# A change to a kernel

A Trainium2 kernel in raw Bass. Each change is traced through the code before it is run; then its result is given, and at the end why.

## The inputs

From the reference program:

~~~python
kernel_name = 'mk_gnn_preln_d2_gnn_r64_d02b62'
~~~

The reference program's inputs, by name, type and shape:

~~~text
x: float32 [50000, 128]
src: int32 [25000]
dst: int32 [25000]
edge_attr_128: float32 [25000, 128]
L0_gnn_W_pre: float32 [128, 256]
L0_gnn_b_pre: float32 [128]
L0_gnn_W_post: float32 [128, 1664]
L0_gnn_b_post: float32 [128]
L0_gnn_W_lin: float32 [128, 128]
L0_gnn_b_lin: float32 [128]
L1_gnn_W1: float32 [256, 256]
L1_gnn_b1: float32 [256]
L1_gnn_W2: float32 [256, 128]
L1_gnn_b2: float32 [128]
~~~

## The kernel

This version passes the check below. Parts that the changes do not touch are left out, as marked.

~~~python
import math
import concourse.bass as bass
from concourse import mybir
ALU = mybir.AluOpType
ACT = mybir.ActivationFunctionType
F32 = mybir.dt.float32
BF16 = mybir.dt.bfloat16
F32R = mybir.dt.float32r
I32 = mybir.dt.int32
P = 128
TILES = 4
CHUNK = P * TILES
LN_EPS = 1e-5
STD_EPS = 1e-5
FAR = 1 << 20
RESET = -3.0e38
AGGS = 4
SCALERS = 3
MX, MN, ME, SD = range(AGGS)
def build(nc, x, src, dst, edge_attr, w_pre, b_pre, w_post, b_post, w_lin, b_lin, w1, b1, w2, b2, out):
    N, F = x.shape
    E = src.shape[0]
    HID = w1.shape[1]
    assert F == P and HID == 2 * P and N >= CHUNK and N < FAR
    NODE_CHUNKS = -(-N // CHUNK)
    EDGE_CHUNKS = -(-E // CHUNK)
    ROWS = 2 * EDGE_CHUNKS
    RW = 2 * P
# ... lines 29 to 33 left out
    keepm_row = nc.dram_tensor("keepm_row", [ROWS * RW], F32, kind="Internal").ap()
    reset_row = nc.dram_tensor("reset_row", [ROWS * RW], BF16, kind="Internal").ap()
    lift_row = nc.dram_tensor("lift_row", [ROWS * RW], BF16, kind="Internal").ap()
    inv_row = nc.dram_tensor("inv_row", [ROWS * RW], F32, kind="Internal").ap()
    table = nc.dram_tensor("table", [N, 2 * P], F32, kind="Internal").ap()
# ... lines 39 to 41 left out
    bank = [nc.alloc_psum_tensor(f"bank{i}", [P, CHUNK], F32) for i in range(8)]
    comb_blocks = [((b - 1) // AGGS, (b - 1) % AGGS,
                    bank[1 + b // 4][:, b % 4 * P:(b % 4 + 1) * P] if b < 12 else bank[0][:, 3 * P:4 * P])
                   for b in range(1, 1 + AGGS * SCALERS)]
    sems = {}
    def sem(name):
        if name not in sems:
            sems[name] = nc.alloc_semaphore(name)
        return sems[name]
    ident = sb("ident", [P, P])
# ... lines 52 to 55 left out
    part_sum = sb("part_sum", [P, SCALERS, P])
    ws_t = sb("ws_t", [P, P])
    wd_t = sb("wd_t", [P, P])
    comb_x = sb("comb_x", [P, P])
    comb_hi = sb("comb_hi", [P, AGGS, SCALERS, P], F32R)
    comb_lo = sb("comb_lo", [P, AGGS, SCALERS, P], F32R)
    comb_sd = sb("comb_sd", [P, SCALERS, P])
    w1_hi = sb("w1_hi", [P, HID], F32R)
    w1_lo = sb("w1_lo", [P, HID], F32R)
    w2_sb = sb("w2_sb", [P, 2, P])
    w1_attr = sb("w1_attr", [P, HID])
# ... lines 67 to 73 left out
    acc_seed = sb("acc_seed", [P, SCALERS * P])
    b_pre_wide = sb("b_pre_wide", [P, P])
    lone_const = sb("lone_const", [P, TILES, P])
    lone_std = sb("lone_std", [P, SCALERS, P])
# ... lines 78 to 80 left out
    dst_i = hd_flat[:, 0:RW + 2].bitcast(I32)
    dst_f = hd_flat[:, RW + 2:2 * RW + 4]
    src_i = hd_flat[:, 2 * RW + 4:3 * RW + 4].bitcast(I32)
    runs = sb("runs", [P, 5, 2, CHUNK])
    work = runs[:, 0:4].rearrange("p q b (n w) -> p (q b n) w", w=RW)
    pos_i = work[:, 15, :].bitcast(I32)
    first = work[:, 0, :]
    final = work[:, 1, :]
    pos1 = work[:, 2, :]
# ... lines 90 to 93 left out
    row_carry = sb("row_carry", [1, P])
    carry_col = sb("carry_col", [P, 1])
    count = work[:, 6, :]
    inv_count = sb("inv_count", [P, RW])
    keepm_sb = sb("keepm_sb", [P, RW])
    keep_sb = sb("keep_sb", [P, RW], BF16)
    reset_sb = sb("reset_sb", [P, RW], BF16)
    lift_sb = sb("lift_sb", [P, RW], BF16)
    far_sb = work[:, 7, :]
    far_diff = work[:, 8, :]
    far_pick = work[:, 9, :]
    to_turn = work[:, 10:15, :]
    index = sb("index", [P, 3, ROWS, 2], I32)
    scale = sb("scale", [P, 3, ROWS, 2])
# ... lines 108 to 128 left out
    nx = sb("nx", [P, 4, TILES, P])
    xdc = sb("xdc", [P, 2, TILES, P])
    nxc = xdc
# ... lines 132 to 143 left out
    w1_sb = run_attr.rearrange("p b (k h) -> p (b k) h", h=HID)[:, 0:2, :]
# ... lines 145 to 151 left out
    x1 = nx[:, 0:2]
    off2 = nx[:, 2]
# ... lines 154 to 165 left out
    N_LO, N_HI, N_LOOP = -6, NODE_CHUNKS + 3, 6
    N_LOOPS = (NODE_CHUNKS - 7 - N_LOOP) // NU
# ... lines 168 to 170 left out
    def run_passes(eng, node_step, edge_step, first_step=N_LO, edge_loop=True):
        for k in range(first_step, N_LOOP):
            node_step(k, 0)
        with eng.Fori(0, N_LOOPS) as i:
            for u in range(NU):
                node_step(N_LOOP + u, i)
        for k in range(N_LOOP + N_LOOPS * NU, N_HI):
            node_step(k, 0)
            if E_LO <= k - N_HI + 1 < 0:
                edge_step(k - N_HI + 1, 0)
        if not edge_loop:
            for k in range(0, E_HI):
                edge_step(k, 0)
            return
        for k in range(0, E_LOOP):
            edge_step(k, 0)
        with eng.Fori(0, E_LOOPS) as i:
            for u in range(EU):
                edge_step(E_LOOP + u, i)
        for k in range(E_LOOP + E_LOOPS * EU, E_HI):
            edge_step(k, 0)
    def node(c):
        return 0 <= c < NODE_CHUNKS
    def edge(c):
        return 0 <= c < EDGE_CHUNKS
    def node_rows(ap, c, i):
        base = min(c * CHUNK, N - CHUNK) + i * (NU * CHUNK)
        return ap[bass.ds(base, CHUNK), :].rearrange("(p j) f -> p j f", j=TILES)
# ... lines 199 to 204 stand in the diff
            sp.dma_start(dst_i[0:1, 1:RW + 2], bass.AP(tensor=d, offset=0, ap=[[RW + 1, 1], [1, RW + 1]])).then_inc(e, 16)
            sp.dma_start(dst_i[1:FULL_ROWS, :],
                         bass.AP(tensor=d, offset=RW - 1, ap=[[RW, FULL_ROWS - 1], [1, RW + 2]])).then_inc(e, 16)
            sp.dma_start(dst_i[FULL_ROWS:ROWS, 0:REST + 1],
                         bass.AP(tensor=d, offset=FULL_ROWS * RW - 1, ap=[[REST + 1, 1], [1, REST + 1]])).then_inc(e, 16)
# ... lines 210 to 215 stand in the diff
            sp.dma_start(w2_sb[:], w2.rearrange("(k p) h -> p k h", p=P)).then_inc(w, 16)
            for j in range(TILES):
                sp.dma_start(b2_all[:, j, :], b2.rearrange("(a f) -> a f", a=1).to_broadcast([P, P])).then_inc(w, 16)
            r = sem("rows_out")
# ... lines 220 to 227 left out
            def node_step(k, i):
                if k == 0:
                    sp.wait_ge(sem("masks_done"), 1)
                    sp.dma_start(keep_row.rearrange("(r w) -> r w", w=RW), keep_sb[0:ROWS, :]).then_inc(r, 16)
                    sp.dma_start(keepm_row.rearrange("(r w) -> r w", w=RW), keepm_sb[0:ROWS, :]).then_inc(r, 16)
                    sp.dma_start(reset_row.rearrange("(r w) -> r w", w=RW), reset_sb[0:ROWS, :]).then_inc(r, 16)
                    sp.dma_start(lift_row.rearrange("(r w) -> r w", w=RW), lift_sb[0:ROWS, :]).then_inc(r, 16)
                    sp.dma_start(inv_row.rearrange("(r w) -> r w", w=RW), inv_count[0:ROWS, :]).then_inc(r, 16)
                first = N_LOOP + N_LOOPS * NU
                if first <= k < first + 4:
                    if k == first:
# ... lines 239 to 245 stand in the diff
                        sp.wait_ge(sem("n_norm1_pool"), c - 3 + NU * i)
                        sp.wait_ge(sem("n_xc"), c - 3 + NU * i)
                    sp.dma_start(nx[:, c % 4], node_rows(x, c, i)).then_inc(sem(f"n_in{c % 4}"), 16)
                c = k
                if node(c):
                    sp.wait_ge(sem("n_norm1"), c + 1 + NU * i)
                    sp.wait_ge(sem("n_norm1_act"), c + 1 + NU * i)
                    sp.wait_ge(sem("n_norm1_pool"), c + 1 + NU * i)
                    sp.wait_ge(sem("n_x1"), c + 1 + NU * i)
                    if c == NODE_CHUNKS - 1:
                        sp.wait_ge(sem(f"n_tabled{(c - 1) % 4}"), 16 * ((c - 1) // 4 + 1))
                    sp.dma_start(node_rows(table, c, i), rows[:, c % 4]).then_inc(sem(f"n_tabled{c % 4}"), 16)
                c = k - 3
                if node(c):
                    sp.wait_ge(sem("n_out"), c + 1 + NU * i)
                    if c == NODE_CHUNKS - 1:
                        sp.wait_ge(sem(f"n_stored{(c - 1) % 2}"), 16 * ((c - 1) // 2 + 1))
                    sp.dma_start(node_rows(out, c, i), nout[:, c % 2]).then_inc(sem(f"n_stored{c % 2}"), 16)
            def edge_step(k, i):
# ... lines 265 to 289 left out
            run_passes(sp, node_step, edge_step)
        @block.gpsimd
        def _(pool):
            fixed = sem("ident_ready")
            pool.memset(ident[:], 0.0).then_inc(sem("ident_zero"), 1)
            pool.iota(pos_i, pattern=[[1, RW]], base=1, channel_multiplier=RW).then_inc(sem("pos_ready"), 1)
# ... lines 296 to 302 stand in the diff
                    pool.wait_ge(sem("n_x1"), c + 1 + NU * i)
                    if c >= 4:
                        pool.wait_ge(sem("n_out"), c - 3 + NU * i)
                    if c == 0:
                        pool.wait_ge(sem("weights_in"), 16 * 7)
                    pool.tensor_tensor(nx1b[:, c % 4], nx1[:, c % 4], b2_all[:], ALU.add).then_inc(sem("n_x1b"), 1)
                c = k + 2
                if node(c):
                    pool.wait_ge(sem(f"n_in{c % 4}"), 16 * (c // 4 + 1) + 16 * i)
                    if c >= 2:
                        pool.wait_ge(sem("n_x1"), c - 1 + NU * i)
                    pool.wait_ge(sem("n_rs1"), c + 1 + NU * i)
# ... lines 315 to 325 stand in the diff
                if c >= 1:
                    pool.wait_ge(sem(f"e_paused{n}"), c)
                pool.memset(pause_go[:, n:n + 1], 0.0).then_inc(sem(f"e_paused{n}"), 1)
            def column(which, c, j):
                return index[:, which, 2 * c + j // 2, j % 2:j % 2 + 1]
            def gather_tile(c, j):
                s = c % 4
                for which, to, of in ((0, hs, table_halves), (1, rows, table)):
                    pool.indirect_dma_start(
                        out=to[:, s, j, :], out_offset=None, in_=of,
# ... lines 336 to 358 left out
            def scatter(c):
# ... lines 360 to 363 left out
                for j in range(TILES):
                    if j == 2:
                        go(5, c, None, 0)
                    pool.indirect_dma_start(
                        out=out, out_offset=bass.IndirectOffsetOnAxis(ap=column(2, c, j), axis=0),
                        in_=eout[:, c % 2, j, :], in_offset=None,
                        bounds_check=N - 1, oob_is_err=False).then_inc(sem(f"e_scattered{c % 4}"), 16)
            def edge_step(k, i):
# ... lines 372 to 375 left out
            run_passes(pool, node_step, edge_step, edge_loop=False)
# ... lines 377 to 379 left out
        def _(pe):
            pe.wait_ge(sem("ident_ready"), 1)
            pe.wait_ge(sem("turn_in"), 16 * 2)
            pe.transpose(bank[0][:, 0:P], w_lin_sb[:], ident[:])
            pe.transpose(bank[0][:, P:2 * P], w_pre_sb[:, 0:P], ident[:])
            pe.transpose(bank[0][:, 2 * P:3 * P], w_pre_sb[:, P:2 * P], ident[:]).then_inc(sem("weights_turned"), 1)
# ... lines 386 to 388 left out
            for s, a, block_psum in comb_blocks:
                b = 1 + s * AGGS + a
                mm = pe.matmul(block_psum, w_post_sb[:, b * P:(b + 1) * P], w_lin_t[:], start=True, stop=True)
            mm.then_inc(sem("comb_ready"), 1)
            for s in range(SCALERS):
                for a in (MX, MN, ME):
                    b = 1 + s * AGGS + a
                    mm = pe.matmul(bank[5][:, (1 + s) * P:(2 + s) * P], w_post_sb[:, b * P:(b + 1) * P], w_lin_t[:],
                                   start=(a == MX), stop=(a == ME))
            mm.then_inc(sem("part_sum_psum"), 1)
# ... lines 399 to 422 stand in the diff
                if node(c):
                    pe.wait_ge(sem("n_norm1"), c + 1 + NU * i)
                    pe.wait_ge(sem("n_norm1_act"), c + 1 + NU * i)
# ... lines 426 to 428 left out
                    for j in range(TILES):
                        mm = pe.transpose(bank[0][:, j * P:(j + 1) * P], nh[:, c % 4, j, :], ident[:])
                    mm.then_inc(sem("n_turn1"), 1)
                c = k - 1
                if node(c):
# ... lines 434 to 436 left out
                    for j in range(TILES):
                        mm = pe.transpose(bank[2][:, j * P:(j + 1) * P], nh2[:, c % 2, j, :], ident[:])
                    mm.then_inc(sem("n_turn2"), 1)
                c = k - 3
                if node(c):
# ... lines 442 to 444 left out
                    for j in range(TILES):
                        for m in range(2):
                            mm = pe.matmul(bank[5][:, j * P:(j + 1) * P], nut[:, c % 2, m, j * P:(j + 1) * P], w2_sb[:, m, :],
                                           start=(m == 0), stop=(m == 1))
                    mm.then_inc(sem("n_out_psum"), 1)
                c = k + 1
                if node(c):
# ... lines 452 to 454 left out
                    for j in range(TILES):
                        mm = pe.matmul(bank[1][:, j * P:(j + 1) * P], nht[:, c % 2, j * P:(j + 1) * P], comb_x[:],
                                       start=True, stop=True)
                    mm.then_inc(sem("n_y_psum"), 1)
                c = k - 2
                if node(c):
                    pe.wait_ge(sem("n_h2l"), c + 1 + NU * i)
                    if c == 0:
                        pe.wait_ge(sem("seed_ready"), 2)
                        pe.wait_ge(sem("turned_out"), 4)
                        pe.wait_ge(sem("w1_ready"), 1)
                        pe.wait_ge(sem("weights_in"), 16 * 7)
                    for m in range(2):
# ... lines 468 to 470 left out
                        pe.matmul(bank[6 + m][:], w1_lo[:, cols], nh2t[:, c % 2, :], start=True, stop=False)
                        pe.matmul(bank[6 + m][:], w1_hi[:, cols], nh2t[:, c % 2, :], start=False, stop=False)
                        pe.matmul(bank[6 + m][:], w1_hi[:, cols], nh2l[:, c % 2, :], start=False, stop=True).then_inc(sem("n_u_psum"), 1)
            def layer0(c, j, i):
# ... lines 475 to 477 left out
                for a in (MX, MN, ME, SD):
                    hi, lo = agg_hi[:, c % 2, a, cols], agg_lo[:, c % 2, a, cols]
                    w_hi, w_lo = (w[:, a].rearrange("p s f -> p (s f)") for w in (comb_hi, comb_lo))
                    if j == 0:
                        pe.wait_ge(sem(f"e_hi{a}"), c + 1 + EU * i)
                    pe.matmul(acc[:, 0:SCALERS * P], hi, w_lo, start=False, stop=False, skip_group_check=True)
                    pe.matmul(acc[:, 0:SCALERS * P], hi, w_hi, start=False, stop=False, skip_group_check=True)
                    if j == 0:
                        pe.wait_ge(sem(f"e_lo{a}"), c + 1 + EU * i)
                    mm = pe.matmul(acc[:, 0:SCALERS * P], lo, w_hi, start=False, stop=(a == SD), skip_group_check=True)
                mm.then_inc(sem("e_layer0"), 1)
            def open_sums():
                pe.wait_ge(sem("n_out"), NODE_CHUNKS)
                pe.wait_ge(sem("n_ut"), 2 * NODE_CHUNKS)
                for acc in (bank[5], bank[6]):
                    mm = pe.matmul(acc[:, 0:SCALERS * P], ident[:], comb_sd[:].rearrange("p s f -> p (s f)"),
                                   start=True, stop=True, skip_group_check=True)
                mm.then_inc(sem("e_sums_open"), 1)
            def turn_sender(c, i):
# ... lines 497 to 501 left out
                for j in range(TILES):
                    mm = pe.transpose(bank[0][:, j * P:(j + 1) * P], hs[:, c % 4, j, :], ident[:])
                mm.then_inc(sem("e_turned_s"), 1)
            def turn_receiver(c, i):
# ... lines 506 to 512 left out
                for j in range(TILES):
                    mm = pe.transpose(bank[1][:, j * P:(j + 1) * P], hd[:, c % 4, j, :], ident[:])
                mm.then_inc(sem("e_turned_d"), 1)
            def turn_attr(c, i):
# ... lines 517 to 521 left out
                for j in range(TILES):
                    mm = pe.transpose(bank[2][:, j * P:(j + 1) * P], attr[:, c % 2, j, :], ident[:])
                mm.then_inc(sem("e_turned_attr"), 1)
# ... lines 525 to 534 left out
            def turn_normed(c, i, last):
                pe.wait_ge(sem("e_norm2"), c + 1 + EU * i)
                if last and c >= 1:
                    pe.wait_ge(sem("e_h2l"), c + EU * i)
                if not last:
                    pe.wait_ge(sem("e_hst"), c + 4 + EU * i)
                for j in range(TILES):
                    mm = pe.transpose(bank[0][:, j * P:(j + 1) * P], h2[:, c % 2, j, :], ident[:])
                mm.then_inc(sem("e_turned2"), 1)
            def hidden(m, b, c, i):
# ... lines 545 to 553 left out
                pe.matmul(bank[b][:], w1_attr[:, cols], run_attr[:, c % 2, :], start=True, stop=False)
                pe.matmul(bank[b][:], w1_lo[:, cols], h2t[:, c % 2, :], start=False, stop=False)
                pe.matmul(bank[b][:], w1_hi[:, cols], h2t[:, c % 2, :], start=False, stop=False)
                pe.wait_ge(sem("e_h2l"), c + 1 + EU * i)
                pe.matmul(bank[b][:], w1_hi[:, cols], h2l[:, c % 2, :], start=False,
                          stop=True).then_inc(sem("e_u_psum"), 1)
            def outputs(c, i):
                pe.wait_ge(sem("e_ut"), 2 * (c + 1) + 2 * EU * i)
                pe.wait_ge(sem("e_b2"), c + 1 + EU * i)
                for j in range(TILES):
                    for m in range(2):
                        mm = pe.matmul(bank[7][:, j * P:(j + 1) * P], ut[:, c % 2, m, j * P:(j + 1) * P], w2_sb[:, m, :],
                                       start=False, stop=(m == 1), skip_group_check=True)
                mm.then_inc(sem("e_out_psum"), 1)
            def edge_step(k, i):
# ... lines 569 to 587 left out
                if behind:
                    hidden(0, 7, k - 1, i)
                    hidden(1, 1, k - 1, i)
                if have:
# ... lines 592 to 598 stand in the diff
            act.dma_start(w_lin_sb[:], w_lin).then_inc(t, 16)
            act.dma_start(w_pre_sb[:], w_pre).then_inc(t, 16)
            act.dma_start(w_post_sb, w_post).then_inc(sem("post_in"), 16)
            with nc.allow_non_contiguous_dma(reason="a bias as one value per partition"):
# ... lines 603 to 618 stand in the diff
                    act.wait_ge(sem("n_mv2"), c + 1 + NU * i)
                    if c >= 2:
                        act.wait_ge(sem("n_rs2"), c - 1 + NU * i)
                    act.activation(nsd2[:, c % 2, :], nmv2[:, c % 2, :, 1], ACT.Sqrt, bias=eps_col[:]).then_inc(sem("n_sd2"), 1)
                c = k + 1
                if node(c):
# ... lines 625 to 629 left out
                if node(c):
# ... lines 631 to 635 left out
                if node(c):
# ... lines 637 to 639 left out
                    act.activation(nsd1[:, c % 2, :], nmv1[:, c % 4, :, 1], ACT.Sqrt, bias=eps_col[:]).then_inc(sem("n_sd1"), 1)
                c = k
                if node(c):
# ... lines 643 to 646 left out
                    for j in range(TILES):
                        last = act.activation(nh2[:, b, j, :], nx1[:, c % 4, j, :], ACT.Identity,
                                              scale=nrs2[:, b, j:j + 1], bias=nms2[:, b, j:j + 1])
                    last.then_inc(sem("n_norm2"), 1)
                c = k + 2
                if node(c):
# ... lines 653 to 656 left out
                    act.activation(nh[:, c % 4, 1, :], nx[:, c % 4, 1, :], ACT.Identity,
                                   scale=nrs1[:, c % 4, 1:2], bias=nms1[:, c % 4, :]).then_inc(sem("n_norm1_act"), 1)
                c = k - 2
                if node(c):
                    for m in range(2):
# ... lines 662 to 664 left out
                        act.activation(nut[:, c % 2, m, :], bank[6 + m][:], ACT.Relu, bias=b1_col[:, m:m + 1]).then_inc(sem("n_ut"), 1)
            def squares(c, i):
# ... lines 667 to 670 left out
                else:
                    act.wait_ge(sem("n_xc"), NODE_CHUNKS)
                    act.wait_ge(sem("n_norm1"), NODE_CHUNKS)
                    act.wait_ge(sem("n_norm1_pool"), NODE_CHUNKS)
                for j in range(TILES):
                    last = act.activation(off2[:, j, :], x1[:, b, j, :], ACT.Square, bias=neg2[:, b, j:j + 1],
                                          accum_out=sq2[:, b, j:j + 1])
                last.then_inc(sem("e_sq2"), 1)
            def spread(c, i):
# ... lines 680 to 682 left out
                act.activation(sd2[:, c % 2, :], sq2[:, c % 2, :], ACT.Sqrt, bias=eps_col[:], scale=1.0 / P).then_inc(sem("e_sd2"), 1)
# ... lines 684 to 695 left out
            def normalise(c, i):
# ... lines 697 to 700 left out
                for j in range(TILES):
                    last = act.activation(h2[:, b, j, :], x1[:, b, j, :], ACT.Identity,
                                          scale=rs2[:, b, j:j + 1], bias=ms2[:, b, j:j + 1])
                last.then_inc(sem("e_norm2"), 1)
# ... lines 705 to 714 left out
            def high_part(a, made, rows, c, i):
# ... lines 716 to 718 left out
                act.activation(agg_hi[:, c % 2, a, :], rows, ACT.Copy).then_inc(sem(f"e_hi{a}"), 1)
# ... lines 720 to 724 left out
            def hidden(m, b, c, i):
# ... lines 726 to 728 left out
                act.activation(ut[:, c % 2, m, :], bank[b][:], ACT.Relu, bias=b1_col[:, m:m + 1]).then_inc(sem("e_ut"), 1)
            def seed(c, j, i):
# ... lines 731 to 736 left out
                act.activation(bank[5 + j % 2][:, 0:SCALERS * P], acc_seed[:], ACT.Copy).then_inc(sem("e_seeded"), 1)
            def scale_attr(c, i):
# ... lines 739 to 741 left out
                for j in range(TILES):
                    last = act.activation(attr[:, c % 2, j, :], attr[:, c % 2, j, :], ACT.Copy,
                                          scale=factor[:, c % 4, 2, j:j + 1])
                last.then_inc(sem("e_attr_scaled"), 1)
            def out_bias(c, i):
                act.wait_ge(sem("e_ut"), 2 * c + 1 + 2 * EU * i)
                act.activation(bank[7][:], b2_all[:].rearrange("p j f -> p (j f)"), ACT.Copy).then_inc(sem("e_b2"), 1)
# ... lines 749 to 751 left out
            def deviation(c, i):
                act.wait_ge(sem("e_var_pos"), c + 1 + EU * i)
                act.activation(var[:], var[:], ACT.Sqrt, bias=eps_col[:]).then_inc(sem("e_std"), 1)
            def edge_step(k, i):
# ... lines 756 to 789 left out
                if ahead:
                    deviation(k + 1, i)
                    high_part(SD, "e_std", var[:], k + 1, i)
                if edge(k + 2):
                    message_squared(k + 2, i)
# ... lines 795 to 801 stand in the diff
            done = [0]
            def after(ins):
                ins.then_inc(chain, 1)
                done[0] += 1
                dve.wait_ge(chain, done[0])
            dve.memset(dst_i, FAR)
            dve.memset(src_i, 0).then_inc(sem("pad_written"), 1)
            dve.memset(eps_col[:], LN_EPS).then_inc(sem("eps_ready"), 1)
            log2 = math.log(2.0)
            for s, v in enumerate((1.0, log2, 1.0 / log2)):
                last = dve.memset(lone_std[:, s, :], math.sqrt(STD_EPS) * v)
            last.then_inc(sem("lone_std_ready"), 1)
            R = slice(0, ROWS)
            dve.wait_ge(sem("weights_turned"), 1)
# ... lines 816 to 839 stand in the diff
                    dve.wait_ge(sem(f"n_in{s}"), 16 * (c // 4 + 1) + 16 * i)
                    for j in range(TILES):
                        last = dve.bn_stats(nbn1[:, b, j, :], nx[:, s, j, :])
                    last.then_inc(sem("n_bn1"), 1)
                if node(k):
# ... lines 845 to 848 left out
                    dve.reciprocal(nrs2[:, b, :], nsd2[:, b, :]).then_inc(sem("n_rs2"), 1)
                if node(k + 3):
                    dve.wait_ge(sem("n_bn1"), k + 4 + NU * i)
                if node(k + 2):
                    c = k + 2
                    dve.wait_ge(sem("n_rs1"), c + 1 + NU * i)
                    dve.scalar_tensor_tensor(nms1[:, c % 4, :], nmv1[:, c % 4, 1, 0:1], -1.0, nrs1[:, c % 4, 1:2],
                                             ALU.mult, ALU.mult).then_inc(sem("n_ms1"), 1)
                if node(k + 3):
                    c, b = k + 3, (k + 3) % 2
                    for j in range(TILES):
                        last = dve.bn_aggr(nmv1[:, c % 4, j, :], nbn1[:, b, j, :])
                    last.then_inc(sem("n_mv1"), 1)
                if node(k + 2):
# ... lines 863 to 866 left out
                    dve.tensor_scalar(nh[:, c % 4, 0, :], nx[:, c % 4, 0, :], nmv1[:, c % 4, 0, 0:1], nrs1[:, c % 4, 0:1],
                                      ALU.subtract, ALU.mult).then_inc(sem("n_norm1"), 1)
                if node(k):
                    b = k % 2
                    dve.wait_ge(sem("n_rs2"), k + 1 + NU * i)
                    dve.scalar_tensor_tensor(nms2[:, b, :], nmv2[:, b, :, 0], -1.0, nrs2[:, b, :],
                                             ALU.mult, ALU.mult).then_inc(sem("n_ms2"), 1)
                if node(k - 1):
# ... lines 875 to 878 left out
                    dve.scalar_tensor_tensor(nh2l[:, c % 2, :], bank[2][:], 0.0, nh2t[:, c % 2, :],
                                             ALU.max, ALU.subtract).then_inc(sem("n_h2l"), 1)
                if node(k - 3):
# ... lines 882 to 886 left out
                    dve.tensor_tensor(nout[:, b], bank[5][:].rearrange("p (j f) -> p j f", j=TILES), nx1b[:, c % 4],
                                      ALU.add).then_inc(sem("n_out"), 1)
                if node(k + 1):
                    c, b = k + 1, (k + 1) % 2
                    dve.wait_ge(sem("n_y_psum"), c + 1 + NU * i)
                    dve.wait_ge(sem("n_xc"), c + 1 + NU * i)
# ... lines 893 to 895 left out
                    dve.tensor_tensor(nx1[:, c % 4], bank[1][:].rearrange("p (j f) -> p j f", j=TILES), nxc[:, b],
                                      ALU.add).then_inc(sem("n_x1"), 1)
                    dve.wait_ge(sem("n_x1"), c + 1 + NU * i)
                    for j in range(TILES):
                        last = dve.bn_stats(nbn2[:, b, j, :], nx1[:, c % 4, j, :])
                    last.then_inc(sem("n_bn2"), 1)
                if node(k + 3):
                    c, b = k + 3, (k + 3) % 2
                    dve.wait_ge(sem("n_sd1"), c + 1 + NU * i)
                    dve.reciprocal(nrs1[:, c % 4, :], nsd1[:, b, :]).then_inc(sem("n_rs1"), 1)
                if node(k + 1):
                    c, b = k + 1, (k + 1) % 2
                    dve.wait_ge(sem("n_bn2"), c + 1 + NU * i)
                    dve.memset(stats_go[:], 0.0)
# ... lines 910 to 918 stand in the diff
                                   ALU.max, ALU.max).then_inc(sem("row_carry_ready"), 1)
# ... lines 920 to 934 stand in the diff
            dve.wait_ge(sem("const_ready"), 1)
            dve.wait_ge(sem("const_psum"), 2)
# ... lines 937 to 955 stand in the diff
                    sem("turned_out"), 1)
                dve.tensor_copy(scale[:, 0:3:2, :, h], turned[:, 3 * ROWS:5 * ROWS].rearrange("p (n r) -> p n r", r=ROWS)).then_inc(
                    sem("turned_out"), 1)
            dve.wait_ge(sem("turned_out"), 4)
            dve.reciprocal(scale[:, 1], scale[:, 0]).then_inc(sem("turned_out"), 1)
# ... lines 961 to 968 left out
            def mix_amp(c, j, i):
# ... lines 970 to 974 left out
                dve.scalar_tensor_tensor(part[:, j % 2, :], acc[:, P:2 * P], factor[:, c % 4, 0, j:j + 1],
                                         xd[:, c % 4, j, :], ALU.mult, ALU.add).then_inc(sem("e_part"), 1)
            def mix_att(c, j, i):
                acc = bank[5 + j % 2]
                dve.wait_ge(sem("e_part"), TILES * c + j + 1 + TILES * EU * i)
                dve.scalar_tensor_tensor(part2[:, j % 2, :], acc[:, 2 * P:3 * P], factor[:, c % 4, 1, j:j + 1],
                                         part[:, j % 2, :], ALU.mult, ALU.add).then_inc(sem("e_part2"), 1)
            def mix_plain(c, j, i):
# ... lines 983 to 987 left out
                if j == 0 and c < 2:
                    dve.wait_ge(sem("n_xc"), NODE_CHUNKS)
                    dve.wait_ge(sem("n_norm1_act"), NODE_CHUNKS)
                    dve.wait_ge(sem("n_norm1_pool"), NODE_CHUNKS)
                dve.scalar_tensor_tensor(x1[:, c % 2, j, :], acc[:, 0:P], 1.0, part2[:, j % 2, :], ALU.mult, ALU.add,
                                         accum_out=sum2[:, c % 2, j:j + 1]).then_inc(sem("e_mixed"), 1)
            def low_part(a, rows, c, i):
# ... lines 995 to 997 left out
                dve.tensor_tensor(agg_lo[:, c % 2, a, :], rows, agg_hi[:, c % 2, a, :],
                                  ALU.subtract).then_inc(sem(f"e_lo{a}"), 1)
            def outputs(c, i):
# ... lines 1001 to 1007 left out
                dve.tensor_tensor(eout[:, b], bank[7][:].rearrange("p (j f) -> p j f", j=TILES), x1[:, b],
                                  ALU.add).then_inc(sem("e_out"), 1)
            def factors(c, i):
# ... lines 1011 to 1014 left out
                dve.reciprocal(rs2[:, b, :], sd2[:, b, :]).then_inc(sem("e_rs2"), 1)
                dve.wait_ge(sem("e_rs2"), c + 1 + EU * i)
                dve.scalar_tensor_tensor(ms2[:, b, :], neg2[:, b, :], 1.0, rs2[:, b, :],
                                         ALU.mult, ALU.mult).then_inc(sem("e_ms2"), 1)
            def normed_low(c, i):
# ... lines 1020 to 1022 left out
                dve.scalar_tensor_tensor(h2l[:, c % 2, :], bank[0][:], 0.0, h2t[:, c % 2, :],
                                         ALU.max, ALU.subtract).then_inc(sem("e_h2l"), 1)
            end = slice(CHUNK - 1, CHUNK)
            def scan_attr(c, i):
# ... lines 1027 to 1033 left out
                dve.tensor_tensor_scan(run_attr[:, b, :], keepm[:, s, :], bank[2][:], run_attr[:, 1 - b, end] if c else 0.0,
                                       ALU.mult, ALU.add).then_inc(sem("e_attr_run"), 1)
            def scan_max(c, i):
# ... lines 1037 to 1045 left out
                dve.tensor_tensor_scan(run_max[:, b, :], reset[:, s, :], bank[3 + c % 2][:],
                                       run_max[:, 1 - b, end] if c else 0.0, ALU.add, ALU.max).then_inc(sem("e_max"), 1)
            def scan_min(c, i):
# ... lines 1049 to 1057 left out
                dve.tensor_tensor_scan(run_min[:, b, :], lift[:, s, :], bank[3 + c % 2][:],
                                       run_min[:, 1 - b, end] if c else 0.0, ALU.add, ALU.min).then_inc(sem("e_min"), 1)
            def scan_sum(c, i):
# ... lines 1061 to 1066 left out
                dve.tensor_tensor_scan(run_sum[:, b, :], keep[:, s, :], bank[3 + c % 2][:],
                                       run_sum[:, 1 - b, end] if c else 0.0, ALU.mult, ALU.add).then_inc(sem("e_sum"), 1)
            def scan_squares(c, i):
# ... lines 1070 to 1075 left out
                dve.tensor_tensor_scan(run_sq[:, b, :], keep[:, s, :], bsq[:, b, :],
                                       run_sq[:, 1 - b, end] if c else 0.0, ALU.mult, ALU.add).then_inc(sem("e_sqsum"), 1)
            def message_mean(c, i):
# ... lines 1079 to 1083 left out
                dve.tensor_tensor(mean_b[:], run_sum[:, b, :], inv[:, s, :], ALU.mult).then_inc(sem("e_mean_b"), 1)
            def square_mean(c, i):
                b, s = c % 2, c % 4
                dve.wait_ge(sem("e_sqsum"), c + 1 + EU * i)
                if c >= 1:
                    dve.wait_ge(sem(f"e_hi{SD}"), c + EU * i)
                    dve.wait_ge(sem(f"e_lo{SD}"), c + EU * i)
                dve.tensor_tensor(var[:], run_sq[:, b, :], inv[:, s, :], ALU.mult).then_inc(sem("e_sq_mean"), 1)
            def variance(c, i):
                dve.wait_ge(sem("e_mean_b2"), c + 1 + EU * i)
                dve.wait_ge(sem("e_sq_mean"), c + 1 + EU * i)
                dve.tensor_tensor(var[:], var[:], mean_b2[:], ALU.subtract).then_inc(sem("e_var"), 1)
# ... lines 1096 to 1099 left out
            def negative_mean(c, i):
                b = c % 2
                dve.wait_ge(sem("e_mixed"), TILES * (c + 1) + TILES * EU * i)
                dve.tensor_scalar(neg2[:, b, :], sum2[:, b, :], -1.0 / P, None, ALU.mult).then_inc(sem("e_neg2"), 1)
            def edge_step(k, i):
# ... lines 1105 to 1134 left out
                    low_part(MN, run_min[:, (k + 1) % 2, :], k + 1, i)
                if have:
                    mix(k, 3, i)
                if ahead:
# ... lines 1139 to 1145 stand in the diff
    import numpy as np
    import concourse.bacc as bacc
    from concourse.bass_utils import run_bass_kernel_spmd
    nc = bacc.Bacc("TRN2", target_bir_lowering=False, num_devices=1)
# ... lines 1150 to 1158 left out
~~~

## The check

Each version is built for the chip and then run in the instruction-level simulator with its race detector on. The run must end, and the outputs must be finite and agree with the reference within bounds. A version can fail by a data race, a semaphore race, a deadlock, NaN or inf, wrong values, a read of memory that it has not written, or a refusal by the build. The simulator fills memory that was never written with NaN and refuses most reads of bytes that still belong to an earlier tile. The race detector takes semaphore waits and drains, with what follows from them, as order. Queue order serves between TensorE's matmuls and transposes, except in the row-tile case below; on another engine it does not order a compute instruction's write after an earlier compute instruction's read, whatever the distance. It also counts as data races, when nothing orders them, two engines on one PSUM bank and 32-partition quadrant, reads included; two matmuls from different row tiles of one tiling mode into one bank and quadrant; and two Pool instructions in which different Q7 cores both read or both write the same 16 partitions, the cores being counted from each operand's start partition. A wait on an engine's compute instruction covers its earlier compute instructions. Most reads of SBUF or PSUM bytes last written under another tensor's name are refused, padding included.

## Change 1, to the kernel above

~~~diff
--- before.py
+++ after.py
@@ -199,6 +199,7 @@
     with nc.Block() as block:
         @block.sync
         def _(sp):
+            sp.dma_start(nx[:, 0], node_rows(x, 0, 0)).then_inc(sem("n_in0"), 16)
             sp.wait_ge(sem("pad_written"), 1)
             e = sem("edge_list_in")
             d = dst.tensor
@@ -210,6 +211,7 @@
             sp.dma_start(src_i[0:FULL_ROWS, :], src[0:FULL_ROWS * RW].rearrange("(r w) -> r w", w=RW)).then_inc(e, 16)
             sp.dma_start(src_i[FULL_ROWS:ROWS, 0:REST],
                          src[FULL_ROWS * RW:E].rearrange("(a w) -> a w", a=1)).then_inc(e, 16)
+            sp.dma_start(nx[:, 1], node_rows(x, 1, 0)).then_inc(sem("n_in1"), 16)
             w = sem("weights_in")
             sp.dma_start(w1_sb, w1.rearrange("(k p) h -> p k h", p=P)).then_inc(w, 16)
             sp.dma_start(b_lin_all[:], b_lin.rearrange("(a f) -> a f", a=1).to_broadcast([P, P])).then_inc(w, 16)
@@ -239,7 +241,7 @@
                         sp.wait_ge(r, 80)
                     load_masks(k - first, 0)
                 c = k + 5
-                if node(c):
+                if node(c) and c >= 2:
                     if c >= 4:
                         sp.wait_ge(sem("n_norm1"), c - 3 + NU * i)
                         sp.wait_ge(sem("n_norm1_act"), c - 3 + NU * i)
@@ -296,7 +298,6 @@
             pool.wait_ge(sem("ident_zero"), 1)
             pool.affine_select(out=ident[:], in_=ident[:], compare_op=ALU.not_equal, fill=1.0, base=0,
                                pattern=[[-1, P]], channel_multiplier=1).then_inc(sem("ident_ready"), 1)
-            pool.wait_ge(sem("const_ready"), 2)
             def node_step(k, i):
                 c = k
                 if node(c):
@@ -315,11 +316,15 @@
                     if c >= 4:
                         pool.wait_ge(sem(f"n_tabled{c % 4}"), 16 * (c // 4) + 16 * i)
                         pool.wait_ge(sem("n_turn1"), c - 3 + NU * i)
-                    pool.tensor_tensor(nxc[:, c % 2], nx[:, c % 4], lone_const[:], ALU.add).then_inc(sem("n_xc"), 1)
+                    if c > 0:
+                        pool.tensor_tensor(nxc[:, c % 2], nx[:, c % 4], lone_const[:], ALU.add).then_inc(sem("n_xc"), 1)
                     for j in (2, 3):
                         last = pool.tensor_scalar(nh[:, c % 4, j, :], nx[:, c % 4, j, :], nmv1[:, c % 4, j, 0:1],
                                                   nrs1[:, c % 4, j:j + 1], ALU.subtract, ALU.mult)
                     last.then_inc(sem("n_norm1_pool"), 1)
+                    if c == 0:
+                        pool.wait_ge(sem("const_ready"), 2)
+                        pool.tensor_tensor(nxc[:, c % 2], nx[:, c % 4], lone_const[:], ALU.add).then_inc(sem("n_xc"), 1)
             def go(n, c, name, count):
                 if name:
                     pool.wait_ge(sem(name), count)
@@ -399,24 +404,17 @@
             pe.wait_ge(sem("start_scanned"), 1)
             pe.transpose(bank[7][0:1, 0:ROWS], start_scan[0:ROWS, RW - 1:RW], ident[0:ROWS, 0:ROWS]).then_inc(sem("row_max_psum"), 1)
             pe.wait_ge(sem("b_post_ready"), 1)
+            pe.wait_ge(sem("part_sum_ready"), 1)
             pe.matmul(bank[5][:, 0:P], b_post_wide[:], w_lin_t[:], start=True, stop=True).then_inc(sem("const_psum"), 1)
             pe.wait_ge(sem("row_carry_ready"), 1)
-            pe.transpose(bank[6][0:ROWS, 0:1], row_carry[0:1, 0:ROWS], ident[0:1, 0:1]).then_inc(sem("carry_psum"), 1)
-            pe.wait_ge(sem("part_sum_ready"), 1)
+            pe.transpose(bank[4][0:ROWS, 0:1], row_carry[0:1, 0:ROWS], ident[0:1, 0:1]).then_inc(sem("carry_psum"), 1)
             pe.wait_ge(sem("comb_copied"), 1)
             pe.wait_ge(sem("lone_std_ready"), 1)
-            pe.wait_ge(sem("count_ready"), 1)
             pe.matmul(bank[6][:, P:(1 + SCALERS) * P], b_pre_wide[:], part_sum[:].rearrange("p s f -> p (s f)"),
                       start=True, stop=True)
             for s in range(SCALERS):
                 mm = pe.matmul(bank[6][:, 0:P], lone_std[:, s, :], comb_sd[:, s, :], start=(s == 0), stop=(s == SCALERS - 1))
             mm.then_inc(sem("const_psum"), 1)
-            for n in range(5):
-                pe.wait_ge(sem("to_turn_ready"), n + 1)
-                for h, to in ((0, bank[4]), (1, bank[7])):
-                    mm = pe.transpose(to[:, n * ROWS:(n + 1) * ROWS], to_turn[0:ROWS, n, h * P:(h + 1) * P],
-                                      ident[0:ROWS, 0:ROWS])
-            mm.then_inc(sem("turned"), 1)
             pe.wait_ge(sem("comb_lo_out"), 1)
             def node_step(k, i):
                 c = k + 1
@@ -592,7 +590,14 @@
                     layer0(k, 3, i)
                 if behind:
                     outputs(k - 1, i)
-            run_passes(pe, node_step, edge_step)
+            node_step(-1, 0)
+            for n in range(5):
+                pe.wait_ge(sem("to_turn_ready"), n + 1)
+                for h, to in ((0, bank[4]), (1, bank[7])):
+                    mm = pe.transpose(to[:, n * ROWS:(n + 1) * ROWS], to_turn[0:ROWS, n, h * P:(h + 1) * P],
+                                      ident[0:ROWS, 0:ROWS])
+            mm.then_inc(sem("turned"), 1)
+            run_passes(pe, node_step, edge_step, first_step=0)
         @block.scalar
         def _(act):
             t = sem("turn_in")
@@ -603,16 +608,6 @@
                 act.dma_start(b_post_col[:], b_post.rearrange("(p a) -> p a", a=1)).then_inc(sem("bias_in"), 16)
                 act.dma_start(b_pre_col[:], b_pre.rearrange("(p a) -> p a", a=1)).then_inc(sem("bias_in"), 16)
                 act.dma_start(b1_col[:], b1.rearrange("(k p) -> p k", p=P)).then_inc(sem("bias_in"), 16)
-            act.wait_ge(sem("comb_ready"), 1)
-            act.activation(comb_x[:], bank[1][:, 0:P], ACT.Copy)
-            for s, a, block_psum in comb_blocks:
-                last = act.activation(comb_hi[:, a, s, :], block_psum, ACT.Copy)
-                if a == SD:
-                    last = act.activation(comb_sd[:, s, :], block_psum, ACT.Copy)
-            last.then_inc(sem("comb_copied"), 1)
-            act.wait_ge(sem("count_ready"), 1)
-            act.activation(to_turn[0:ROWS, 3, :], count[0:ROWS, :], ACT.Ln, bias=1.0).then_inc(sem("amp_ready"), 1)
-            act.wait_ge(sem("eps_ready"), 1)
             def node_step(k, i):
                 c = k
                 if node(c):
@@ -795,7 +790,27 @@
                 if ahead:
                     if k >= 0:
                         seed(k + 1, 0, i)
-            run_passes(act, node_step, edge_step)
+            act.wait_ge(sem("eps_ready"), 1)
+            node_step(-3, 0)
+            node_step(-2, 0)
+            act.wait_ge(sem("comb_ready"), 1)
+            act.activation(comb_x[:], bank[1][:, 0:P], ACT.Copy)
+            for s, a, block_psum in comb_blocks:
+                last = act.activation(comb_hi[:, a, s, :], block_psum, ACT.Copy)
+                if a == SD:
+                    last = act.activation(comb_sd[:, s, :], block_psum, ACT.Copy)
+            last.then_inc(sem("comb_copied"), 1)
+            act.wait_ge(sem("part_sum_psum"), 1)
+            act.activation(part_sum[:].rearrange("p s f -> p (s f)"), bank[5][:, P:(1 + SCALERS) * P],
+                           ACT.Copy).then_inc(sem("part_sum_ready"), 1)
+            act.wait_ge(sem("count_ready"), 1)
+            act.activation(to_turn[0:ROWS, 3, :], count[0:ROWS, :], ACT.Ln, bias=1.0).then_inc(sem("amp_ready"), 1)
+            act.wait_ge(sem("weights_in"), 16 * 7)
+            act.activation(w1_attr[:], w1_sb[:, 1, :], ACT.Copy)
+            act.activation(w1_hi[:], w1_sb[:, 0, :], ACT.Copy).then_inc(sem("w1_rounded"), 1)
+            act.wait_ge(sem("const_ready"), 2)
+            act.activation(acc_seed[:], bank[6][:, P:(1 + SCALERS) * P], ACT.Copy).then_inc(sem("seed_ready"), 1)
+            run_passes(act, node_step, edge_step, first_step=-1)
         @block.vector
         def _(dve):
             chain = sem("dve_setup")
@@ -816,24 +831,6 @@
             dve.tensor_copy(w_lin_t[:], bank[0][:, 0:P])
             dve.tensor_copy(wd_t[:], bank[0][:, P:2 * P])
             dve.tensor_copy(ws_t[:], bank[0][:, 2 * P:3 * P]).then_inc(sem("weights_copied"), 1)
-            dve.wait_ge(sem("edge_list_in"), 16 * 5)
-            dve.wait_ge(sem("pos_ready"), 1)
-            dve.tensor_copy(pos1[R], pos_i[R])
-            dve.tensor_scalar(to_turn[R, 0, :], src_i[R], 2.0, None, ALU.mult).then_inc(sem("to_turn_ready"), 1)
-            after(dve.tensor_copy(dst_f[R], dst_i[R]))
-            dve.tensor_scalar(to_turn[R, 1, :], dst_f[R, 1:RW + 1], float(N - 1), None, ALU.min).then_inc(sem("to_turn_ready"), 1)
-            dve.tensor_tensor(first[R], dst_f[R, 1:RW + 1], dst_f[R, 0:RW], ALU.not_equal)
-            after(dve.tensor_tensor(final[R], dst_f[R, 1:RW + 1], dst_f[R, 2:RW + 2], ALU.not_equal))
-            dve.tensor_scalar(keep_sb[R], first[R], -1.0, 1.0, ALU.mult, ALU.add)
-            dve.tensor_scalar(reset_sb[R], first[R], RESET, None, ALU.mult)
-            dve.tensor_scalar(lift_sb[R], first[R], -RESET, None, ALU.mult)
-            after(dve.tensor_tensor(start_mark[R], first[R], pos1[R], ALU.mult))
-            dve.tensor_tensor_scan(start_scan[R], start_mark[R], start_mark[R], 0.0, ALU.max, ALU.max).then_inc(sem("start_scanned"), 1)
-            after(dve.tensor_scalar(far_sb[R], pos1[R], float(FAR), None, ALU.add))
-            after(dve.tensor_tensor(far_diff[R], dst_f[R, 1:RW + 1], far_sb[R], ALU.subtract))
-            after(dve.tensor_tensor(far_pick[R], far_diff[R], final[R], ALU.mult))
-            dve.tensor_tensor(to_turn[R, 2, :], far_pick[R], far_sb[R], ALU.add).then_inc(sem("to_turn_ready"), 1)
-            dve.memset(row_carry[:], 0.0)
             def node_step(k, i):
                 if node(k + 3):
                     c, b, s = k + 3, (k + 3) % 2, (k + 3) % 4
@@ -910,9 +907,26 @@
                     for j in range(TILES):
                         last = dve.bn_aggr(nmv2[:, b, j, :], nbn2[:, b, j, :])
                     last.then_inc(sem("n_mv2"), 1)
-            dve.wait_ge(sem("part_sum_psum"), 1)
-            dve.tensor_copy(part_sum[:].rearrange("p s f -> p (s f)"),
-                            bank[5][:, P:(1 + SCALERS) * P]).then_inc(sem("part_sum_ready"), 1)
+            node_step(-3, 0)
+            node_step(-2, 0)
+            dve.wait_ge(sem("edge_list_in"), 16 * 5)
+            dve.wait_ge(sem("pos_ready"), 1)
+            dve.tensor_copy(pos1[R], pos_i[R])
+            dve.tensor_scalar(to_turn[R, 0, :], src_i[R], 2.0, None, ALU.mult).then_inc(sem("to_turn_ready"), 1)
+            after(dve.tensor_copy(dst_f[R], dst_i[R]))
+            dve.tensor_scalar(to_turn[R, 1, :], dst_f[R, 1:RW + 1], float(N - 1), None, ALU.min).then_inc(sem("to_turn_ready"), 1)
+            dve.tensor_tensor(first[R], dst_f[R, 1:RW + 1], dst_f[R, 0:RW], ALU.not_equal)
+            after(dve.tensor_tensor(final[R], dst_f[R, 1:RW + 1], dst_f[R, 2:RW + 2], ALU.not_equal))
+            dve.tensor_scalar(keep_sb[R], first[R], -1.0, 1.0, ALU.mult, ALU.add)
+            dve.tensor_scalar(reset_sb[R], first[R], RESET, None, ALU.mult)
+            dve.tensor_scalar(lift_sb[R], first[R], -RESET, None, ALU.mult)
+            after(dve.tensor_tensor(start_mark[R], first[R], pos1[R], ALU.mult))
+            dve.tensor_tensor_scan(start_scan[R], start_mark[R], start_mark[R], 0.0, ALU.max, ALU.max).then_inc(sem("start_scanned"), 1)
+            after(dve.tensor_scalar(far_sb[R], pos1[R], float(FAR), None, ALU.add))
+            after(dve.tensor_tensor(far_diff[R], dst_f[R, 1:RW + 1], far_sb[R], ALU.subtract))
+            after(dve.tensor_tensor(far_pick[R], far_diff[R], final[R], ALU.mult))
+            dve.tensor_tensor(to_turn[R, 2, :], far_pick[R], far_sb[R], ALU.add).then_inc(sem("to_turn_ready"), 1)
+            dve.memset(row_carry[:], 0.0)
             dve.wait_ge(sem("row_max_psum"), 1)
             after(dve.tensor_copy(row_max[0:1, R], bank[7][0:1, 0:ROWS]))
             dve.tensor_tensor_scan(row_carry[0:1, 1:ROWS], row_max[0:1, 0:ROWS - 1], row_max[0:1, 0:ROWS - 1], 0.0,
@@ -920,15 +934,14 @@
             dve.wait_ge(sem("bias_in"), 16 * 3)
             dve.tensor_copy(b_pre_wide[:], b_pre_col[:].to_broadcast([P, P]))
             dve.tensor_copy(b_post_wide[:], b_post_col[:].to_broadcast([P, P])).then_inc(sem("b_post_ready"), 1)
+            dve.wait_ge(sem("comb_copied"), 1)
+            for s, a, block_psum in comb_blocks:
+                last = dve.tensor_tensor(comb_lo[:, a, s, :], block_psum, comb_hi[:, a, s, :], ALU.subtract)
+            last.then_inc(sem("comb_lo_out"), 1)
             dve.wait_ge(sem("carry_psum"), 1)
-            after(dve.tensor_copy(carry_col[R], bank[6][0:ROWS, 0:1]))
+            after(dve.tensor_copy(carry_col[R], bank[4][0:ROWS, 0:1]))
             after(dve.tensor_scalar(seg_start[R], start_scan[R], carry_col[R], None, ALU.max))
             dve.scalar_tensor_tensor(count[R], pos1[R], 1.0, seg_start[R], ALU.add, ALU.subtract).then_inc(sem("count_ready"), 1)
-            dve.wait_ge(sem("count_ready"), 1)
-            after(dve.reciprocal(inv_count[R], count[R]))
-            dve.scalar_tensor_tensor(keepm_sb[R], count[R], -1.0, inv_count[R], ALU.add, ALU.mult).then_inc(sem("masks_done"), 1)
-            dve.wait_ge(sem("amp_ready"), 1)
-            dve.tensor_copy(to_turn[R, 4, :], inv_count[R]).then_inc(sem("to_turn_ready"), 2)
             dve.wait_ge(sem("weights_in"), 16 * 7)
             dve.wait_ge(sem("const_psum"), 1)
             dve.tensor_tensor(edge_const[:], bank[5][:, 0:P], b_lin_all[:], ALU.add).then_inc(sem("const_ready"), 1)
@@ -937,19 +950,16 @@
             for j in range(TILES):
                 last = dve.tensor_tensor(lone_const[:, j, :], bank[6][:, 0:P], edge_const[:], ALU.add)
             last.then_inc(sem("const_ready"), 1)
-            node_step(-3, 0)
-            node_step(-2, 0)
-            dve.tensor_copy(acc_seed[:, 0:P], bank[6][:, P:2 * P])
-            dve.tensor_copy(acc_seed[:, P:SCALERS * P], bank[6][:, 2 * P:(1 + SCALERS) * P]).then_inc(sem("seed_ready"), 1)
+            dve.wait_ge(sem("count_ready"), 1)
+            after(dve.reciprocal(inv_count[R], count[R]))
+            dve.scalar_tensor_tensor(keepm_sb[R], count[R], -1.0, inv_count[R], ALU.add, ALU.mult).then_inc(sem("masks_done"), 1)
+            dve.wait_ge(sem("amp_ready"), 1)
+            dve.tensor_copy(to_turn[R, 4, :], inv_count[R]).then_inc(sem("to_turn_ready"), 2)
+            dve.wait_ge(sem("w1_rounded"), 1)
+            dve.tensor_tensor(w1_lo[:], w1_sb[:, 0, :], w1_hi[:], ALU.subtract).then_inc(sem("w1_ready"), 1)
             dve.wait_ge(sem("seed_ready"), 1)
             dve.tensor_tensor(acc_seed[:, 0:P], acc_seed[:, 0:P], bank[6][:, 0:P], ALU.subtract).then_inc(sem("seed_ready"), 1)
-            dve.wait_ge(sem("comb_copied"), 1)
-            for s, a, block_psum in comb_blocks:
-                last = dve.tensor_tensor(comb_lo[:, a, s, :], block_psum, comb_hi[:, a, s, :], ALU.subtract)
-            last.then_inc(sem("comb_lo_out"), 1)
-            dve.tensor_copy(w1_attr[:], w1_sb[:, 1, :])
-            after(dve.tensor_copy(w1_hi[:], w1_sb[:, 0, :]))
-            dve.tensor_tensor(w1_lo[:], w1_sb[:, 0, :], w1_hi[:], ALU.subtract).then_inc(sem("w1_ready"), 1)
+            node_step(-1, 0)
             dve.wait_ge(sem("turned"), 1)
             for h, turned in ((0, bank[4]), (1, bank[7])):
                 dve.tensor_copy(index[:, :, :, h], turned[:, 0:3 * ROWS].rearrange("p (n r) -> p n r", r=ROWS)).then_inc(
@@ -1139,7 +1149,7 @@
                     low_part(SD, var[:], k + 1, i)
                 if have:
                     negative_mean(k, i)
-            run_passes(dve, node_step, edge_step, first_step=-1)
+            run_passes(dve, node_step, edge_step, first_step=0)
 _NAMES = ["x", "src", "dst", "edge_attr_128", "L0_gnn_W_pre", "L0_gnn_b_pre", "L0_gnn_W_post", "L0_gnn_b_post",
           "L0_gnn_W_lin", "L0_gnn_b_lin", "L1_gnn_W1", "L1_gnn_b1", "L1_gnn_W2", "L1_gnn_b2"]
 def kernel(**inputs):
~~~

### Trace

1. The hunks, in order.
- SP: the load of `nx[:, 0]` (`n_in0`) goes to the top; the load of `nx[:, 1]` (`n_in1`) follows the edge list; `node_step` loads only `c >= 2`.
- Pool: the top wait `const_ready` 2 goes; for `c == 0` the `nxc` add moves behind the two `tensor_scalar`s and takes that wait.
- PE: the `part_sum_ready` wait moves ahead of the `bank[5][:, 0:P]` matmul; the carry transpose moves from `bank[6]` to `bank[4]`; the `count_ready` wait goes; the `to_turn` transposes (`bank[4]`, `bank[7]`) move behind `node_step(-1, 0)`.
- ACT: `node_step(-3)` and `(-2)` run first, then the comb copies. New on ACT are the copies of `part_sum` (`bank[5]`), `w1_attr`, `w1_hi` (`w1_rounded`) and `acc_seed` (`bank[6]`).
- DVE: `node_step(-3)` and `(-2)` come ahead of the edge setup; `comb_lo` is earlier; the carry is read from `bank[4]`; `masks_done`, `w1_lo` and the seed subtraction come later; `node_step(-1)` stands before the wait on `turned`; `first_step=0`.

2. SP counts. `n_in0` and `n_in1` each still get one 16 for chunks 0 and 1, and consumers wait `16 * (c // 4 + 1)` = 16. Chunk 4 waits `n_xc` 1 and the three `n_norm1` counts at 1, as before. Inside the loop k is 6 or more, so c is 11 or more and `c >= 2` holds. No earlier writer of `nx` is printed.

3. Deadlock in the early node steps?
- DVE `node_step(-3)`: `bn_stats` of chunk 0 needs `n_in0`. `bn_aggr` gives `n_mv1` 1, then DVE waits `n_sd1` 1.
- ACT's `nsd1` Sqrt supplies it. Its chunk offset is left out; the DVE wait fits k+3, and ACT runs -3 right after `eps_ready`.
- DVE `node_step(-2)`: `n_ms1`, `n_norm1` 1, `n_sd1` 2. ACT step -2 gives `n_norm1_act` 1.
- Pool at k = -2 gives `n_norm1_pool` 1, then waits `const_ready` 2.
Apart from Pool's `const_ready` 2 wait, none of these needs the edge list or PSUM, so the chain moves.

4. Setup chain.
- DVE: `start_scanned`. PE: `row_max_psum`. DVE: `row_carry_ready`, `b_post_ready`.
- ACT: `comb_copied`, then `part_sum_ready`. Both PE producers precede PE's `start_scanned` wait.
- DVE: `comb_lo_out`. PE: `const_psum` 1, `carry_psum`, `const_psum` 2, then waits `comb_lo_out`, already given.
- DVE: `count_ready`, `const_ready` 1 and 2. ACT: Ln (`amp_ready`), `w1_rounded`, seed copy. DVE: `to_turn_ready` 5, `w1_ready`, `seed_ready` 2.
- PE `node_step(-1)`: `n_turn1` for chunk 0, then `n_y_psum` after `nht`, which ACT step -1 writes (those waits are left out).
- DVE `node_step(-1)` waits `n_y_psum` 1 and `n_xc` 1; Pool gives the latter after `const_ready` 2. PE then turns, and DVE passes `turned`.
No cycle appears among the printed waits.

5. `bank[5]`. ACT reads columns P to 4P after `part_sum_psum`, which is on the last of those matmuls. PE's write of `[:, 0:P]` is now behind `pe.wait_ge(sem("part_sum_ready"), 1)`. DVE's `edge_const` read is behind `const_psum` 1, hence after ACT's read. The `n_out_psum` matmuls come in step 3, after the `c == 0` waits `seed_ready` 2 and `turned_out` 4 in step 2.

6. Banks 0 to 3. ACT's reads end at `comb_copied`; DVE's `comb_lo` reads wait on it. PE's first node writes to `bank[0]` and `bank[1]` stand behind `comb_lo_out`. DVE's weight copies from `bank[0]` precede that increment.

7. `bank[4]`. The comb blocks use `1 + b // 4` for b up to 11, so banks 1 to 3 and `bank[0]`; `bank[4]` has no earlier printed user. PE writes the carry, and DVE reads it after `carry_psum`. The first turn into `bank[4]` (n = 0) waits only `to_turn_ready` 1, given long before. What orders it after DVE's `carry_col` read? The removed `pe.wait_ge(sem("count_ready"), 1)` did so before, because `count` follows that copy on DVE. PE's remaining printed waits are `comb_copied` and `lone_std_ready`, both given before the carry copy, `comb_lo_out`, which is now incremented before the carry copy, and `n_norm1` 1 and `n_norm1_act` 1, which are incremented in steps -2, earlier still.

8. Is there an indirect path? PE's `n_y_psum` matmul in `node_step(-1)` reads `nht`. Its waits are left out (452 to 454), as is the writer (625 to 629), which sits in ACT's `c = k + 1` block; no printed DVE or Pool line writes `nht`. ACT reaches step -1 only after `act.wait_ge(sem("count_ready"), 1)` and `const_ready` 2. So the matmul's necessary wait on the `nht` copy follows `count_ready`, and the turns are queued after that wait. The order is carried through ACT: carry copy, `after`, `count_ready`, ACT, `nht`, PE. The exact wait line is not printed. The `bank[7]` read of `row_max` is covered directly by `row_carry_ready`.

9. `bank[6]`. PE writes P to 4P, then 0 to P, and increments `const_psum` to 2. The first write needs no earlier reader now that the carry has left this bank. DVE's `lone_const` reads end at `const_ready` 2. ACT's copy waits `const_ready` 2, so it follows both PE's writes and DVE's reads. DVE's subtraction reads `bank[6][:, 0:P]` after `seed_ready` 1. PE's next write waits `seed_ready` 2. Each pair of engines on this bank is serial.

10. `const_ready` increments. DVE gives 1, waits for 1 itself, then gives 2; unchanged. `seed_ready` goes to 1 from ACT and to 2 from DVE behind a wait for 1, so each wait has one meaning. `to_turn_ready`: all increments are on DVE, 1+1+1+2 = 5, the last behind `amp_ready`.

11. `w1`. ACT waits `weights_in` 112, copies `w1_attr`, then `w1_hi` with `w1_rounded`, which covers the earlier copy. DVE waits on it and gives `w1_ready`; PE waits on that. ACT writing an F32R tile already occurs with `comb_hi`, from PSUM; the SBUF F32 source is an ordinary ACTIVATE operand, and the Trainium skill does not say more on F32R outputs. `w1_sb` aliases `run_attr`, whose first write is `scan_attr` on DVE, much later and after many waits on ACT's node steps.

12. DVE neighbours. `memset(row_carry)` to the scan is separated by `after(row_max copy)`. `count` is read by the reciprocal after DVE's own `count_ready` wait. `keepm_sb` follows `after`; the `to_turn` 4 copy reads `inv_count` after that same wait. `masks_done` covers `keep_sb`, `reset_sb` and `lift_sb`. `edge_const` to `lone_const` keeps `const_ready` 1. The `done` counter follows trace order, and the node steps do not use it.

13. Pool. For `c == 0` the `n_xc` increment now follows `n_norm1_pool`; counts stay c + 1. `lone_const` is read after `const_ready` 2, and later chunks follow that wait on the same queue. The `nxc` add reads `nx[:, 0]`, which the `tensor_scalar`s before it also read. All operands start at partition 0 over 128 partitions, so each core keeps its own 16.

14. Weighing. No certain fault was found. The riskiest new access is the first turn into `bank[4]` against DVE's carry read. It lost its direct `count_ready` wait and is ordered only through ACT's `count_ready` and `const_ready` waits and PE's unprinted wait on `nht`. Should that path be missing, a PSUM race would be the first failure. The forecast is a pass.

Verdict before the run: it passes the check (chance of passing: 70 in 100).

### Result

The version passed the check. It also gave the right result on a Trainium2 chip.

## Why change 1 passed

A near version failed with a data race:

~~~text
PsumBankConflict: PSUM bank conflict (core 0): DVE READ(bank6) and the earlier Activation READ(bank6) both use PSUM bank 6, partitions 0-31, and nothing orders them: the earlier instruction is Activation instruction #30 and engine DVE is only synchronized with Activation instructions through #26.
Prior Instruction I-5874 : ACT Activation wait:S[const_psum]>=2 out=[dt.float32@acc_seed_set:[[384, 128], [1, 384]]] in=[dt.float32@bank6_set+128:[[512, 128], [1, 384]], 0, 1, 0] func=ActivationFunctionType.Copy  update:S[seed_ready]++1
[cut]
~~~

From that version to this one:

~~~diff
--- before.py
+++ after.py
@@ -809,5 +809,5 @@
             act.activation(w1_attr[:], w1_sb[:, 1, :], ACT.Copy)
             act.activation(w1_hi[:], w1_sb[:, 0, :], ACT.Copy).then_inc(sem("w1_rounded"), 1)
-            act.wait_ge(sem("const_psum"), 2)
+            act.wait_ge(sem("const_ready"), 2)
             act.activation(acc_seed[:], bank[6][:, P:(1 + SCALERS) * P], ACT.Copy).then_inc(sem("seed_ready"), 1)
             run_passes(act, node_step, edge_step, first_step=-1)
~~~

The change puts a ScalarE reader on `bank[6]`: `act.activation(acc_seed[:], bank[6][:, P:(1 + SCALERS) * P], ACT.Copy)`. VectorE also reads that bank, at `bank[6][:, 0:P]`, in the four `lone_const` adds and in the seed subtraction. The deciding rule is in the check and in the Trainium skill's page "PSUM — Partial Sum Buffer": two engines on one bank and 32-partition quadrant collide, read against read and at disjoint columns too. The message agrees.

The line that holds is `act.wait_ge(sem("const_ready"), 2)`. The second `const_ready` increment sits on the last `lone_const` add, which stands behind DVE's `const_psum` 2 wait, so ACT's copy follows both PE's writes and DVE's four reads. The subtraction follows the copy through `dve.wait_ge(sem("seed_ready"), 1)`.

The near version waited on `const_psum` 2. That orders ACT after PE only, and releases ACT and DVE together. The message names the ACT side: `wait:S[const_psum]>=2`, output `acc_seed_set`, 384 columns from offset 128 of bank 6. The DVE instruction is cut; it is likely a `lone_const` add, since the subtraction waits on `seed_ready`. In the earlier kernel the printed setup reads of `bank[6]` were all DVE instructions, so beside PE's writes no second engine read the bank during the setup. The near version on a chip: not run.

The trace in hindsight. Step 9 decided it: it found that ACT's wait on `const_ready` 2 places the `acc_seed` copy after DVE's `lone_const` reads, the pair behind the near version's conflict. No step that bears on the outcome is found false. Step 1 lists `w1_lo` among what comes later on DVE, but it moved from behind the seed subtraction to ahead of it.

Step 14 ranked the `bank[4]` turn against the `carry_col` read as the riskiest access. Its closure in step 8 rested on left-out lines (the writer of `nht` and PE's wait on it). The pass settles that the race detector found an order there; it does not show which wait supplies it. Step 3 rested on the left-out chunk offset of the `nsd1` Sqrt, and step 4 on left-out waits; the run ended, so no cycle exists.

To carry over. When a PSUM evacuation moves from VectorE to ScalarE, list every other engine's access to that bank and quadrant, reads at other columns included. Check that the moved copy waits on a semaphore raised after those accesses, or that they are ordered behind the copy, since two readers that both wait only on the producing matmul are released at once.
